# A change to a kernel

A Trainium2 kernel in raw Bass. Each change is traced through the code before it is run; then its result is given, and at the end why.

## The inputs

From the reference program:

~~~python
kernel_name = 'mk_conv_attn_hybrid_d2_conv_nhwc512_r4_12e8d4'
~~~

The reference program's inputs, by name, type and shape:

~~~text
x: float32 [8, 16, 16, 128]
L0_conv_Wf: float32 [128, 16]
L0_conv_bf: float32 [16]
L0_conv_Wg: float32 [128, 16]
L0_conv_bg: float32 [16]
L0_conv_Wh: float32 [128, 16]
L0_conv_bh: float32 [16]
L0_conv_Wv: float32 [16, 128]
L0_conv_bv: float32 [128]
L0_conv_gamma: float32 []
L1_attn_v: float32 [128, 1]
L1_attn_W1: float32 [128, 128]
L1_attn_W2: float32 [128, 128]
L1_attn_W3: float32 [128, 128]
L1_ffn_Wr: float32 [8, 128]
L1_ffn_br: float32 [8]
L1_ffn_W1: float32 [8, 128, 256]
L1_ffn_b1: float32 [8, 256]
L1_ffn_W2: float32 [8, 256, 128]
L1_ffn_b2: float32 [8, 128]
~~~

## The kernel

This version passes the check below.

~~~python
from contextlib import ExitStack
import numpy as np
import concourse.bass as bass
from concourse import mybir
F32 = mybir.dt.float32
BF16 = mybir.dt.bfloat16
F16 = mybir.dt.float16
I32 = mybir.dt.int32
U32 = mybir.dt.uint32
ALU = mybir.AluOpType
ACT = mybir.ActivationFunctionType
AX_X = mybir.AxisListType.X
P = 128
B = 8
S = 256
D = 128
DH = 16
WIN = 5
OLD = WIN - 1
HALF = S // P
TS = 16
TILES = S // TS
E = 8
HID = 256
HH = HID // P
UNITS = E * HH
LEAD = 7
ACC_LAG = 11
W5 = WIN * B
W4 = OLD * B
HCOLS = (S + WIN) * B
B2_STEP = 14
EPS = 1e-5
WS = 64.0
WARM = 384
NODES = 64
NODE_H = (np.log(22.0) - np.log(1e-8)) / (NODES - 1)
def node_constants():
    a = np.exp(np.log(1e-8) + NODE_H * np.arange(NODES)).astype(np.float32)
    h = np.float32(NODE_H)
    return a, h, float(np.sum(float(h) * np.tanh(a.astype(np.float64))))
def shape_constants():
    a, h, _ = node_constants()
    c = np.zeros((P, 2 * P + 1 + E + W4), np.float32)
    c[:, 0:P] = np.eye(P)
    c[0:NODES, P:2 * P] = h * np.float32(WS)
    c[NODES, P:2 * P] = -1.0
    c[0:NODES, 2 * P] = a / 2
    c[:, 2 * P + 1:2 * P + 1 + E] = np.arange(E)
    for j in range(OLD):
        c[:, 2 * P + 1 + E + j * B:2 * P + 1 + E + (j + 1) * B] = np.log(OLD - j) * WS
    return c
def build(nc, x, Wf, bf, Wg, bg, Wh, bh, Wv, bv, gamma, v, W1, W2, W3, Wr, br, F1, b1, F2, b2, consts, out):
    K0 = node_constants()[2]
    x_tok_dram = x.rearrange("b h w c -> b (h w) c").rearrange("b (u p) c -> p (b u) c", p=P)
    out_dram = out.rearrange("b h w c -> b (h w) c")
    with ExitStack() as ctx:
        def sb(name, shape, dt=F32):
            return ctx.enter_context(nc.sbuf_tensor(name, shape, dt))
        def pair(name, shape, dt=F32):
            return [sb(f"{name}{i}", shape, dt) for i in range(2)]
        def sem(name):
            return ctx.enter_context(nc.semaphore(name))
        bank = [ctx.enter_context(nc.psum_tensor(f"bank{i}", [P, 512], F32)) for i in range(8)]
        cst = sb("cst", [P, 2 * P + 1 + E + W4])
        ident = cst[:, 0:P]
        fold_w = cst[:, P:2 * P]
        half_nodes = cst[0:NODES, 2 * P:2 * P + 1]
        iota8 = cst[:, 2 * P + 1:2 * P + 1 + E]
        g_init = cst[:, 2 * P + 1 + E:]
        w1 = sb("w1", [P, D])
        w2 = sb("w2", [P, D])
        w3 = sb("w3", [P, D])
        w13 = sb("w13", [P, D])
        vcol = sb("vcol", [P, 1])
        vrep = sb("vrep", [P, P])
        def parts(name, n):
            return [sb(f"{name}_{i}", [P, n], F16) for i in range(2)]
        w2p, w3p, w13p, vp, nvp, wrp = (parts(n, P if n != "wrp" else E) for n in ("w2p", "w3p", "w13p", "vp", "nvp", "wrp"))
        f1p = parts("f1p", E * HID)
        f1s = sb("f1s", [P, E * HID])
        wfg = sb("wfg", [P, 48])
        wh = sb("wh", [P, DH])
        bfg = sb("bfg", [48, 1])
        bhc = sb("bhc", [DH, 1])
        gam = sb("gam", [DH, 1])
        wv = sb("wv", [DH, P])
        bvc = sb("bvc", [P, 1])
        wr_rows = sb("wr_rows", [E, D])
        wrT = sb("wrT", [P, E])
        brb = sb("brb", [P, E])
        f1 = sb("f1", [P, E, HID])
        f2 = sb("f2", [P, UNITS, D])
        b1_rows = sb("b1_rows", [UNITS, P])
        b1T = sb("b1T", [P, UNITS])
        b2s = sb("b2s", [P, D])
        neghalf = sb("neghalf", [P, HALF])
        x_tok = sb("x_tok", [P, B * HALF, D])
        xT = sb("xT", [P, B, S])
        fT = sb("fT", [DH, B, S])
        gT = sb("gT", [DH, B, S])
        hh = sb("hh", [P, B * HALF, DH])
        nmax = pair("nmax", [P, HALF])
        esum = pair("esum", [P, HALF])
        rsum = pair("rsum", [P, HALF])
        prob = pair("prob", [P, HALF, S])
        probT = pair("probT", [P, HALF, S])
        ctxT = pair("ctxT", [DH, S])
        t1T = sb("t1T", [P, S, B])
        bst = pair("bst", [P, HALF, 6])
        bmv = pair("bmv", [P, HALF, 2])
        bve = pair("bve", [P, HALF])
        brs = pair("brs", [P, HALF])
        bnm = pair("bnm", [P, HALF])
        hn = pair("hn", [P, HALF, D])
        hT = sb("hT", [P, S + WIN, B])
        hp = [sb(f"hp{i}", [P, S + WIN, B], F16) for i in range(2)]
        Tf = pair("Tf", [P, W5])
        Tp = [pair(f"Tp{i}_", [P, W5], F16) for i in range(2)]
        th = pair("th", [P, W5, 2])
        GF = pair("GF", [P, W4])
        Z = pair("Z", [NODES, W4])
        DE = pair("DE", [P, W5, 2])
        CC = pair("CC", [P, W5 + B, 2])
        C16 = pair("C16", [P, B, 2], F16)
        R2 = pair("R2", [P, B], F16)
        yh = sb("yh", [P, B])
        ybuf = pair("ybuf", [P, TS, B])
        t2T = sb("t2T", [P, B, TS])
        acc = pair("acc", [P, D])
        mst = sb("mst", [P, 6])
        mmv = sb("mmv", [P, 2])
        mve = sb("mve", [P, 1])
        mrs = sb("mrs", [P, 1])
        xn = sb("xn", [P, D])
        xnT = [pair(f"xnT{i}_", [P, P], F16) for i in range(2)]
        lg = sb("lg", [P, E])
        top = sb("top", [P, 8])
        topi = sb("topi", [P, 8], U32)
        topf = sb("topf", [P, 8])
        mask0 = sb("mask0", [P, E])
        mask = sb("mask", [P, E])
        dl = sb("dl", [P, E])
        ul = sb("ul", [P, E])
        rl = sb("rl", [P, E])
        u1 = sb("u1", [P, E])
        mask1 = sb("mask1", [P, E])
        negone = sb("negone", [P, 1])
        el = sb("el", [P, E])
        es = sb("es", [P, 1])
        ers = sb("ers", [P, 1])
        rprob = sb("rprob", [P, E])
        r2 = sb("r2", [P, E])
        comb = pair("comb", [P, P])
        combT = sb("combT", [P, P])
        hid = pair("hid", [P, P])
        psA = bank[0:2]
        psS = bank[2:4]
        psH = bank[4]
        psO = bank[5:7]
        psT = bank[7]
        def hidden(k, u):
            return (psA if k >= TILES and u % 2 else [psH] * 2)[0][:, 0:P]
        ld_cst, ld_w, ld_attn, ld_bias, ld_ffn = (sem(n) for n in ("ld_cst", "ld_w", "ld_attn", "ld_bias", "ld_ffn"))
        ld_x = [sem(f"ld_x{g}") for g in range(4)]
        prep = sem("prep")
        b2_zero = sem("b2_zero")
        pads, init = sem("pads"), sem("init")
        xt_ps, xt_sb, xt_sb_act, fg_ps, f_sb, g_sb, hh_ps, hh_sb = (
            sem(n) for n in ("xt_ps", "xt_sb", "xt_sb_act", "fg_ps", "f_sb", "g_sb", "hh_ps", "hh_sb"))
        wt_ps, wt_sb = sem("wt_ps"), sem("wt_sb")
        sc_ps, mx_done, exp_done, rs_done, pn_done = (sem(n) for n in ("sc_ps", "mx_done", "exp_done", "rs_done", "pn_done"))
        pt_ps, pt_sb, cx_ps, cx_sb, o_ps, t1_done = (sem(n) for n in ("pt_ps", "pt_sb", "cx_ps", "cx_sb", "o_ps", "t1_done"))
        tk_ps, bst_done, bmv_done, bve_done, brs_done, bnm_done = (
            sem(n) for n in ("tk_ps", "bst_done", "bmv_done", "bve_done", "brs_done", "bnm_done"))
        hn_done, ht_ps, ht_done = sem("hn_done"), sem("ht_ps"), sem("ht_done")
        h1_done, h2_done = sem("h1_done"), sem("h2_done")
        split, fsplit = sem("split"), sem("fsplit")
        projected = sem("projected")
        t1_ready = sem("t1_ready")
        tf_ready = sem("tf_ready")
        t2_ready = sem("t2_ready")
        score_ready = sem("score_ready")
        th_ready = sem("th_ready")
        crit_ready = sem("crit_ready")
        z_ready = sem("z_ready")
        r1_ready = sem("r1_ready")
        r2_ready = sem("r2_ready")
        g_ready = sem("g_ready")
        f_ready = sem("f_ready")
        y_ready = sem("y_ready")
        yh_ready = sem("yh_ready")
        c_ready = sem("c_ready")
        d_ready = sem("d_ready")
        e_ready = sem("e_ready")
        t2_done, tok_ps, copied, stats, aggr, ve_done, rstd_done, xn_done, xn_ps, xnT_done, xnT2_done, lg_ps = (
            sem(n) for n in ("t2_done", "tok_ps", "copied", "stats", "aggr", "ve_done", "rstd_done", "xn_done",
                             "xn_ps", "xnT_done", "xnT2_done", "lg_ps"))
        lg_done, top_done, topi_done, topf_done, m0_done, mask_done, dl_done, ul_done, rl_done, r2_done, el_done = (
            sem(n) for n in ("lg_done", "top_done", "topi_done", "topf_done", "m0_done", "mask_done", "dl_done",
                             "ul_done", "rl_done", "r2_done", "el_done"))
        u1_done, m1_done = sem("u1_done"), sem("m1_done")
        es_done, ers_done, comb_done, ct_ps, ct_done, b2_ps, b2_done = (
            sem(n) for n in ("es_done", "ers_done", "comb_done", "ct_ps", "ct_done", "b2_ps", "b2_done"))
        prob_done = sem("prob_done")
        up_ps, gelu_done = sem("up_ps"), sem("gelu_done")
        down_ps, acc_done = sem("down_ps"), sem("acc_done")
        stored = sem("stored")
        SPLITS = 4 * 2 + 2 + 2
        block = ctx.enter_context(nc.Block())
        def bc(ap, n=WIN):
            return ap.unsqueeze(1).to_broadcast([P, n, B])
        def in5(ap):
            return ap.rearrange("p (w b) -> p w b", b=B)
        def over_tiles(eng, tile):
            for k in range(TILES):
                tile(k, TS * k, TS, True)
            tile(TILES, TS * TILES, TS, False)
            tile(TILES + 1, TS * (TILES + 1), ACC_LAG, False)
        def experts_step(k, base, i, last):
            j, jb = k - 1, base - TS
            j2, jb2 = k - 2, base - 2 * TS
            has, has2 = j >= 0 and not last, j2 >= 0
            unit = expert = None
            if i >= LEAD and has:
                unit = (j % 2, jb, i - LEAD)
            if i < LEAD and has2:
                unit = (j2 % 2, jb2, i - LEAD + UNITS)
            if i >= ACC_LAG and (i - ACC_LAG) % 2 == 0 and has:
                expert = (j % 2, jb, (i - ACC_LAG) // 2)
            if i < ACC_LAG and (i - ACC_LAG) % 2 == 0 and has2 and (i + TS - ACC_LAG) // 2 < E:
                expert = (j2 % 2, jb2, (i + TS - ACC_LAG) // 2)
            return ((j % 2, jb) if has else None), unit, expert
        @block.sync
        def _(sp):
            sp.dma_start(cst[:, :], consts).then_inc(ld_cst, 16)
            for g in range(4):
                sp.dma_start(x_tok[:, 4 * g:4 * g + 4, :], x_tok_dram[:, 4 * g:4 * g + 4, :]).then_inc(ld_x[g], 16)
            for dst, src in ((w1[:, :], W1), (w2[:, :], W2), (w3[:, :], W3), (vcol[:, :], v)):
                sp.dma_start(dst, src).then_inc(ld_w, 16)
            sp.dma_start(brb[:, :], br.partition_broadcast(P)).then_inc(ld_ffn, 16)
            sp.dma_start(wr_rows[:, :], Wr).then_inc(ld_ffn, 16)
            sp.dma_start(b1_rows[:, :], b1.rearrange("e (u p) -> (e u) p", p=P)).then_inc(ld_ffn, 16)
            sp.wait_ge(b2_zero, 1)
            sp.dma_start(b2s[0:E, :], b2).then_inc(ld_ffn, 16)
            sp.dma_start(f1[:, :, :], F1.rearrange("e d h -> d e h")).then_inc(ld_ffn, 16)
            sp.dma_start(f2[:, :, :], F2.rearrange("e (u p) d -> p (e u) d", p=P)).then_inc(ld_ffn, 16)
            def store(j, base):
                end = base + TS
                sp.wait_ge(acc_done, end)
                sp.wait_ge(b2_done, end)
                sp.dma_start(out_dram[:, base:base + TS, :], acc[j % 2][:, :]).then_inc(stored, 16)
            for j in range(TILES):
                store(j, j * TS)
            sp.wait_ge(stored, (TILES + 1) * TS)
        @block.gpsimd
        def _(pool):
            for t in [hT] + hp:
                pool.memset(t[:, S:S + WIN, :], 0.0).then_inc(pads, 1)
            pool.memset(neghalf[:, :], -0.5).then_inc(pads, 1)
            pool.memset(negone[:, :], -1.0).then_inc(pads, 1)
            pool.dma_start(bhc[:, :], bh.rearrange("(p o) -> p o", o=1)).then_inc(ld_bias, 16)
            pool.dma_start(bvc[:, :], bv.rearrange("(p o) -> p o", o=1)).then_inc(ld_bias, 16)
            pool.dma_start(gam[:, :], gamma.partition_broadcast(DH)).then_inc(ld_bias, 16)
            pool.memset(acc[1][:, :], 0.0).then_inc(stored, TS)
            for t in comb:
                pool.memset(t[:, :], 0.0).then_inc(pads, 1)
            pool.wait_ge(pads, 7)
            for b in range(B):
                pool.wait_ge(bve_done, b + 1)
                pool.tensor_tensor(brs[b % 2][:, :], bve[b % 2][:, :], neghalf[:, :], ALU.pow).then_inc(brs_done, 1)
            pool.tensor_scalar(f1s[:, :], f1[:, :, :].rearrange("p e h -> p (e h)"), WS, None, ALU.mult).then_inc(fsplit, 1)
            pool.wait_ge(fsplit, 1)
            pool.tensor_copy(f1p[0][:, :], f1s[:, :]).then_inc(fsplit, 1)
            pool.wait_ge(fsplit, 2)
            pool.tensor_tensor(f1p[1][:, :], f1s[:, :], f1p[0][:, :], ALU.subtract).then_inc(fsplit, 1)
            def tile(k, base, steps, chain):
                early, _, _ = experts_step(k, base, 0, k > TILES)
                if early:
                    par, jb = early
                    pool.wait_ge(y_ready, jb + TS)
                    t1 = t1T[:, :, :].rearrange("p t b -> p (t b)")[:, jb * B:(jb + TS) * B]
                    pool.tensor_tensor(t2T[:, :, :].rearrange("p b t -> p t b"), in5(t1), ybuf[par][:, :, :], ALU.add
                                       ).then_inc(t2_done, TS)
                    pool.wait_ge(aggr, jb + TS)
                    pool.tensor_scalar(mve[:, :], mmv[:, 1:2], 1.0, EPS, ALU.mult, ALU.add).then_inc(ve_done, TS)
                    pool.wait_ge(ve_done, jb + TS)
                    pool.tensor_tensor(mrs[:, :], mve[:, :], neghalf[:, 0:1], ALU.pow).then_inc(rstd_done, TS)
                    pool.wait_ge(rstd_done, jb + TS)
                    pool.wait_ge(copied, jb + TS)
                    pool.tensor_scalar(xn[:, :], acc[par][:, :], mmv[:, 0:1], mrs[:, 0:1], ALU.subtract, ALU.mult
                                       ).then_inc(xn_done, TS)
                    pool.wait_ge(topi_done, jb + TS)
                    pool.tensor_copy(topf[:, :], topi[:, :]).then_inc(topf_done, TS)
                    pool.wait_ge(topf_done, jb + TS)
                    pool.tensor_scalar(mask0[:, :], iota8, topf[:, 0:1], None, ALU.is_equal).then_inc(m0_done, TS)
                    pool.tensor_scalar(mask1[:, :], iota8, topf[:, 1:2], None, ALU.is_equal).then_inc(m1_done, TS)
                    pool.wait_ge(m0_done, jb + TS)
                    pool.wait_ge(m1_done, jb + TS)
                    pool.tensor_tensor(mask[:, :], mask0[:, :], mask1[:, :], ALU.add).then_inc(mask_done, TS)
                    pool.wait_ge(ul_done, jb + TS)
                    pool.tensor_scalar(u1[:, :], ul[:, :], 1.0, 1.0, ALU.mult, ALU.add).then_inc(u1_done, TS)
                    pool.wait_ge(u1_done, jb + TS)
                    pool.wait_ge(r2_done, jb + TS)
                    pool.tensor_tensor(el[:, :], u1[:, :], r2[:, :], ALU.mult).then_inc(el_done, TS)
                    pool.wait_ge(mask_done, jb + TS)
                    pool.wait_ge(el_done, jb + TS)
                    pool.tensor_tensor(rprob[:, :], el[:, :], mask[:, :], ALU.mult).then_inc(prob_done, TS)
                    pool.wait_ge(es_done, jb + TS)
                    pool.tensor_tensor(ers[:, :], es[:, :], negone[:, :], ALU.pow).then_inc(ers_done, TS)
                    pool.wait_ge(ers_done, jb + TS)
                    pool.wait_ge(prob_done, jb + TS)
                    pool.tensor_scalar(comb[par][:, 0:E], rprob[:, :], ers[:, 0:1], None, ALU.mult).then_inc(comb_done, TS)
            over_tiles(pool, tile)
        @block.scalar
        def _(act):
            act.dma_start(wfg[:, 0:DH], Wf).then_inc(ld_attn, 16)
            act.dma_start(wfg[:, 32:32 + DH], Wg).then_inc(ld_attn, 16)
            act.dma_start(bfg[0:DH, :], bf.rearrange("(p o) -> p o", o=1)).then_inc(ld_attn, 16)
            act.dma_start(bfg[32:32 + DH, :], bg.rearrange("(p o) -> p o", o=1)).then_inc(ld_attn, 16)
            act.dma_start(wh[:, :], Wh).then_inc(ld_attn, 16)
            act.dma_start(wv[:, :], Wv).then_inc(ld_attn, 16)
            for g in (1, 3):
                act.wait_ge(xt_ps, g + 1)
                act.copy(xT[:, 2 * g:2 * g + 2, :].rearrange("p b s -> p (b s)"), bank[g][:, :]).then_inc(xt_sb_act, 1)
            def copy_g(c):
                act.wait_ge(ld_attn, 16 * 6)
                act.wait_ge(fg_ps, c + 1)
                act.activation(gT[:, 2 * c:2 * c + 2, :].rearrange("p b s -> p (b s)"), bank[6 + c % 2][32:32 + DH, :],
                               ACT.Identity, bias=bfg[32:32 + DH, 0:1]).then_inc(g_sb, 1)
            def copy_hh():
                act.wait_ge(hh_ps, 1)
                act.copy(hh[:, :, :].rearrange("p i d -> p (i d)"), bank[4][:, 0:B * HALF * DH]).then_inc(hh_sb, 1)
            def exp_rows(b):
                act.wait_ge(mx_done, b + 1)
                if b >= 2:
                    act.wait_ge(pt_ps, b - 1)
                for u in range(HALF):
                    act.activation(prob[b % 2][:, u, :], bank[b % 2][:, u * S:(u + 1) * S], ACT.Exp,
                                   bias=nmax[b % 2][:, u:u + 1], accum_out=esum[b % 2][:, u:u + 1]).then_inc(exp_done, 1)
            def copy_probT(b):
                act.wait_ge(pt_ps, b + 1)
                if b >= 2:
                    act.wait_ge(cx_ps, b - 1)
                act.copy(probT[b % 2][:, :, :].rearrange("p j n -> p (j n)"), bank[2 + b % 2][:, :]).then_inc(pt_sb, 1)
            def normalise(b):
                act.wait_ge(bnm_done, b + 1)
                act.wait_ge(brs_done, b + 1)
                if b >= 2:
                    act.wait_ge(ht_ps, b - 1)
                for u in range(HALF):
                    act.activation(hn[b % 2][:, u, :], bank[6][:, u * P:(u + 1) * P], ACT.Identity,
                                   bias=bnm[b % 2][:, u:u + 1], scale=brs[b % 2][:, u:u + 1]).then_inc(hn_done, 1)
            def copy_hT(b):
                act.wait_ge(ht_ps, b + 1)
                act.copy(hp[0][:, 0:S, b], bank[7][:, 0:S]).then_inc(h1_done, 1)
                act.copy(hT[:, 0:S, b], bank[7][:, 0:S]).then_inc(ht_done, 1)
            copy_g(0)
            for i in range(B + 4):
                if i < 3:
                    copy_g(i + 1)
                if i < B:
                    exp_rows(i)
                if i == B:
                    act.wait_ge(prep, 2)
                    act.activation(ul[:, :], vrep[:, 0:E], ACT.Gelu)
                if i == 1:
                    copy_hh()
                if 0 <= i - 1 < B:
                    copy_probT(i - 1)
                if 0 <= i - 4 < B:
                    copy_hT(i - 4)
                if 0 <= i - 3 < B:
                    normalise(i - 3)
            def tanh_of_item(p):
                act.activation(Tp[0][p][:, :], psA[p][:, 0:W5], ACT.Tanh, scale=1 / WS).then_inc(t1_ready, 1)
                act.activation(Tf[p][:, :], psA[p][:, 0:W5], ACT.Tanh, scale=1 / WS).then_inc(tf_ready, 1)
            def gelu_of_unit(k, jp, jb, u):
                act.wait_ge(up_ps, jb + u + 1)
                act.activation(hid[u % 2][:, :], hidden(k, u), ACT.Gelu, bias=b1T[:, u:u + 1], scale=1 / WS
                               ).then_inc(gelu_done, 1)
            act.wait_ge(projected, 1)
            tanh_of_item(1)
            act.wait_ge(z_ready, 1)
            act.activation(GF[1][0:NODES, :], Z[1][:, :], ACT.Tanh, bias=half_nodes, scale=half_nodes).then_inc(f_ready, 1)
            def tile(k, base, steps, chain):
                for i in range(steps):
                    first = k == 0 and i == 0
                    n = base + i
                    p = (i - 1) % 2
                    early, unit, _ = experts_step(k, base, i, k > TILES)
                    if chain and not first:
                        act.wait_ge(projected, n + 1)
                        tanh_of_item(p)
                    before = experts_step(k, base, i - 1, False)[1] if i else experts_step(k - 1, base - TS, TS - 1, False)[1]
                    if before and (chain or (k == TILES and i == 0)):
                        gelu_of_unit(k - 1 if i == 0 else k, *before)
                    if early:
                        par, jb = early
                        if i == 8:
                            act.wait_ge(dl_done, jb + TS)
                            act.activation(ul[:, :], dl[:, :], ACT.Tanh, scale=0.5).then_inc(ul_done, TS)
                    if chain and not first:
                        act.wait_ge(score_ready, n)
                        act.activation(th[p][:, 0:W4, 1], psS[p][:, 0:W4], ACT.Tanh, bias=-K0 / 2, scale=0.5 / WS
                                       ).then_inc(th_ready, 1)
                        act.activation(GF[p][:, 0:W4 - B], psS[p][:, B:W4], ACT.Relu, bias=K0 * WS, scale=-1.0
                                       ).then_inc(g_ready, 1)
                        act.wait_ge(th_ready, n)
                        act.activation(Z[p][:, 0:W4 - B], th[p][0:NODES, B:W4, 1], ACT.Abs).then_inc(z_ready, 1)
                    if early and i == 1:
                        act.wait_ge(stats, jb + TS)
                        if k >= 2:
                            act.wait_ge(stored, jb)
                        act.copy(acc[par][:, :], psT[:, 0:P]).then_inc(copied, TS)
                    if early and i == 4:
                        act.wait_ge(xn_ps, jb + TS)
                        act.copy(xnT[0][par][:, :], psT[:, 0:P]).then_inc(xnT_done, TS)
                    if early and i == 8:
                        act.wait_ge(ul_done, jb + TS)
                        act.activation(rl[:, :], ul[:, :], ACT.Identity, bias=1.0, scale=-1.0).then_inc(rl_done, TS)
                    if unit and not chain:
                        gelu_of_unit(k, *unit)
                    if chain and not first:
                        act.wait_ge(z_ready, n + 1)
                        act.wait_ge(g_ready, n + 1)
                        act.activation(GF[p][0:NODES, :], Z[p][:, :], ACT.Tanh, bias=half_nodes, scale=half_nodes).then_inc(f_ready, 1)
            over_tiles(act, tile)
        @block.tensor
        def _(pe):
            pe.wait_ge(ld_cst, 16)
            for g in range(4):
                pe.wait_ge(ld_x[g], 16)
                for c in range(4):
                    mm = pe.transpose(bank[g][:, c * P:(c + 1) * P], x_tok[:, 4 * g + c, :], ident)
                mm.then_inc(xt_ps, 1)
            def project_fg(c):
                pe.wait_ge((xt_sb, xt_sb_act)[c % 2], c // 2 + 1)
                if c == 0:
                    pe.wait_ge(ld_attn, 16 * 6)
                    pe.wait_ge(prep, 1)
                if c >= 2:
                    pe.wait_ge(f_sb, c - 1)
                    pe.wait_ge(g_sb, c - 1)
                pe.matmul(bank[6 + c % 2][0:48, :], wfg[:, :], xT[:, 2 * c:2 * c + 2, :].rearrange("p b s -> p (b s)"),
                          start=True, stop=True).then_inc(fg_ps, 1)
            def project_h():
                pe.wait_ge(xt_sb, 2)
                pe.wait_ge(xt_sb_act, 2)
                for t in range(B * HALF):
                    mm = pe.matmul(bank[4][:, t * DH:(t + 1) * DH],
                                   xT[:, t // HALF, (t % HALF) * P:(t % HALF + 1) * P], wh[:, :], start=True, stop=True)
                mm.then_inc(hh_ps, 1)
                pe.wait_ge(ld_ffn, 16 * 6)
                pe.transpose(bank[5][:, 0:E], wr_rows[:, :], ident[0:E, 0:E])
                pe.transpose(bank[5][:, 64:64 + UNITS], b1_rows[:, :], ident[0:UNITS, 0:UNITS]).then_inc(wt_ps, 1)
            def scores(b):
                pe.wait_ge(f_sb, b // 2 + 1)
                pe.wait_ge(g_sb, b // 2 + 1)
                if b < 2:
                    pe.wait_ge((xt_sb, xt_sb_act)[b], 1)
                if b >= 2:
                    pe.wait_ge(exp_done, 2 * (b - 1))
                for u in range(HALF):
                    mm = pe.matmul(bank[b % 2][:, u * S:(u + 1) * S], fT[:, b, u * P:(u + 1) * P], gT[:, b, :],
                                   start=True, stop=True)
                mm.then_inc(sc_ps, 1)
            def transpose_prob(b):
                pe.wait_ge(pn_done, b + 1)
                if b >= 2:
                    pe.wait_ge(pt_sb, b - 1)
                for j in range(HALF):
                    for u in range(HALF):
                        mm = pe.transpose(bank[2 + b % 2][:, j * S + u * P:j * S + (u + 1) * P],
                                          prob[b % 2][:, u, j * P:(j + 1) * P], ident)
                mm.then_inc(pt_ps, 1)
            def context(b):
                pe.wait_ge(pt_sb, b + 1)
                pe.wait_ge(hh_sb, 1)
                if b >= 1:
                    pe.wait_ge(cx_sb, b)
                for j in range(HALF):
                    mm = pe.matmul(bank[4][0:DH, 0:S], hh[:, HALF * b + j, :], probT[b % 2][:, j, :],
                                   start=(j == 0), stop=(j == HALF - 1))
                mm.then_inc(cx_ps, 1)
            def project_out(b):
                pe.wait_ge(cx_sb, b + 1)
                pe.wait_ge(wt_sb, 1)
                if b >= 1:
                    pe.wait_ge(t1_done, b)
                pe.matmul(bank[5][:, 0:S], wv[:, :], ctxT[b % 2][:, :], start=True, stop=True).then_inc(o_ps, 1)
            def transpose_t1(b):
                pe.wait_ge(t1_done, b + 1)
                if b >= 1:
                    pe.wait_ge(hn_done, 2 * b)
                    pe.wait_ge(bst_done, 2 * b)
                for u in range(HALF):
                    mm = pe.transpose(bank[6][:, u * P:(u + 1) * P], t1T[:, u * P:(u + 1) * P, b], ident)
                mm.then_inc(tk_ps, 1)
            def transpose_h(b):
                pe.wait_ge(hn_done, 2 * (b + 1))
                if b >= 1:
                    pe.wait_ge(ht_done, b)
                    pe.wait_ge(h2_done, b)
                for u in range(HALF):
                    mm = pe.transpose(bank[7][:, u * P:(u + 1) * P], hn[b % 2][:, u, :], ident)
                mm.then_inc(ht_ps, 1)
            project_fg(0)
            for i in range(B + 4):
                if i < 3:
                    project_fg(i + 1)
                if i < B:
                    scores(i)
                if 0 <= i - 3 < B:
                    transpose_t1(i - 3)
                if 0 <= i - 2 < B:
                    context(i - 2)
                if 0 <= i - 4 < B:
                    transpose_h(i - 4)
                if i == 0:
                    project_h()
                if 0 <= i - 1 < B:
                    transpose_prob(i - 1)
                if 0 <= i - 2 < B:
                    project_out(i - 2)
            pe.wait_ge(pads, 3)
            pe.wait_ge(h1_done, B)
            pe.wait_ge(h2_done, B)
            pe.wait_ge(exp_done, 2 * B)
            pe.wait_ge(split, SPLITS)
            PRODUCTS = [(0, 0), (1, 0), (0, 1)]
            ALL_PRODUCTS = PRODUCTS + [(1, 1)]
            def product(out, weight, data, start, stop, which=PRODUCTS):
                for n, (i, j) in enumerate(which):
                    mm = pe.matmul(out, weight[i], data[j], start=(start and n == 0),
                                   stop=(stop and n == len(which) - 1))
                return mm
            w2w, w3w, w13w, vw, nvw = ([t[:, :] for t in w] for w in (w2p, w3p, w13p, vp, nvp))
            def h_parts(k, i, steps):
                return [hp[j][:, k * TS + i:k * TS + i + steps, :].rearrange("p t b -> p (t b)") for j in range(2)]
            product(psA[1][:, 0:W5], w2w, h_parts(0, 0, WIN), True, True).then_inc(projected, 1)
            warm_in = hp[0][:, 0:WARM // B, :].rearrange("p t b -> p (t b)")
            def early_work(i, par, jb):
                if i == 0:
                    pe.wait_ge(t2_done, jb + TS)
                    pe.transpose(psT[:, 0:P], t2T[:, :, :].rearrange("p b t -> p (b t)"), ident).then_inc(tok_ps, TS)
                if i == 3:
                    pe.wait_ge(xn_done, jb + TS)
                    pe.transpose(psT[:, 0:P], xn[:, :], ident).then_inc(xn_ps, TS)
                if i == 5:
                    pe.wait_ge(xnT_done, jb + TS)
                    pe.wait_ge(xnT2_done, jb + TS)
                    for n, (i3, j2) in enumerate(PRODUCTS):
                        mm = pe.matmul(psT[:, 0:E], xnT[j2][par][:, :], wrp[i3][:, :], start=(n == 0),
                                       stop=(n == len(PRODUCTS) - 1))
                    mm.then_inc(lg_ps, TS)
                if i == 11:
                    pe.wait_ge(comb_done, jb + TS)
                    pe.transpose(psT[:, 0:P], comb[par][:, :], ident).then_inc(ct_ps, TS)
                if i == 13:
                    pe.wait_ge(ct_done, jb + TS)
                    pe.matmul(psT[:, 0:P], combT[:, :], b2s[:, :], start=True, stop=True).then_inc(b2_ps, TS)
            def tile(k, base, steps, chain):
                for i in range(steps):
                    first = k == 0 and i == 0
                    n = base + i
                    p = (i - 1) % 2
                    early, unit, _ = experts_step(k, base, i, k > TILES)
                    q = i % 2
                    if chain and not first:
                        relu = [bc(C16[p][:, :, 1]), bc(R2[p][:, :])]
                        pe.wait_ge(r1_ready, n)
                        product(in5(psA[p][:, 0:W5]), w3w, relu, False, False, ALL_PRODUCTS[:2])
                        if k == 0 and i == 1:
                            pe.wait_ge(t2_ready, 1)
                        product(psS[p][:, 0:W4], nvw, [Tp[j][1 - p][:, B:W5] for j in range(2)], True, False)
                        pe.wait_ge(r2_ready, n)
                        product(in5(psA[p][:, 0:W5]), w3w, relu, False, True, ALL_PRODUCTS[2:]).then_inc(projected, 1)
                    if chain:
                        if first:
                            pe.wait_ge(tf_ready, 1)
                        product(psA[q][:, 0:W5], w2w, h_parts(k, i + 1, WIN), True, False)
                    if chain and not first:
                        pe.wait_ge(g_ready, n)
                        pe.wait_ge(f_ready, n)
                        pe.matmul(psS[p][:, 0:W4], fold_w, GF[1 - p][:, :], start=False, stop=False)
                        tanh4 = [Tp[j][p][:, 0:W4] for j in range(2)]
                        pe.wait_ge(t1_ready, n + 1)
                        product(psS[p][:, 0:W4], vw, tanh4, False, False, PRODUCTS[:2])
                    if chain:
                        product(in5(psA[q][:, 0:W5]), w13w, [bc(h) for h in h_parts(k, i, 1)],
                                False, False)
                    if chain and not first:
                        pe.wait_ge(t2_ready, n + 1)
                        product(psS[p][:, 0:W4], vw, tanh4, False, True, PRODUCTS[2:]).then_inc(score_ready, 1)
                    if chain and not first:
                        pe.matmul(psA[p][:, 64:64 + WARM], w2w[0], warm_in, start=True, stop=True)
                    _, before, _ = (experts_step(k, base, i - 1, k > TILES) if i else
                                    experts_step(k - 1, base - TS, TS - 1, k - 1 > TILES))
                    if before and not (k >= TILES and unit):
                        pe.wait_ge(gelu_done, before[1] + before[2] + 1)
                    elif before:
                        pe.wait_ge(gelu_done, before[1] + before[2] + (1 if k == TILES and i == 0 else 0))
                    if unit:
                        jp, jb, u = unit
                        if not before:
                            if k == 1 and u == 0:
                                pe.wait_ge(fsplit, 3)
                            else:
                                pe.wait_ge(gelu_done, jb + u)
                        product(hidden(k, u), [f1p[m][:, u * P:(u + 1) * P] for m in range(2)],
                                [xnT[m][jp][:, :] for m in range(2)], True, True, ALL_PRODUCTS).then_inc(up_ps, 1)
                    if before:
                        jp, jb, u = before
                        e, half = u // HH, u % HH
                        pe.wait_ge(gelu_done, jb + u + 1)
                        if half == 0 and not (k == 1 and e < 2):
                            pe.wait_ge(acc_done, jb + 2 * (e - 2) + 2)
                        mm = pe.matmul(psO[e % 2][:, 0:D], hid[u % 2][:, :], f2[:, u, :],
                                       start=(half == 0), stop=(half == HH - 1))
                        if half == HH - 1:
                            mm.then_inc(down_ps, 2)
                    if early:
                        early_work(i, *early)
            over_tiles(pe, tile)
        @block.vector
        def _(dve):
            def split2(whole, to, done):
                dve.tensor_scalar(to[0][:, :], whole, WS, None, ALU.mult).then_inc(split, 1)
                dve.wait_ge(split, done + 1)
                dve.scalar_tensor_tensor(to[1][:, :], whole, WS, to[0][:, :], ALU.mult, ALU.subtract).then_inc(split, 1)
                return done + 2
            dve.memset(b2s[:, :], 0.0).then_inc(b2_zero, 1)
            dve.memset(wfg[:, DH:32], 0.0).then_inc(prep, 1)
            for g in (0, 2):
                dve.wait_ge(xt_ps, g + 1)
                dve.tensor_copy(xT[:, 2 * g:2 * g + 2, :].rearrange("p b s -> p (b s)"), bank[g][:, :]).then_inc(xt_sb, 1)
            dve.wait_ge(ld_w, 16 * 4)
            dve.tensor_copy(vrep[:, :], vcol[:, 0:1].to_broadcast([P, P])).then_inc(prep, 1)
            dve.tensor_tensor(w13[:, :], w1[:, :], w3[:, :], ALU.add).then_inc(prep, 1)
            def copy_f(c):
                dve.wait_ge(ld_attn, 16 * 6)
                dve.wait_ge(fg_ps, c + 1)
                dve.tensor_scalar(fT[:, 2 * c:2 * c + 2, :].rearrange("p b s -> p (b s)"), bank[6 + c % 2][0:DH, :],
                                  bfg[0:DH, 0:1], None, ALU.add).then_inc(f_sb, 1)
            copy_f(0)
            def split_weights():
                dve.wait_ge(prep, 3)
                done = 0
                for whole, to in ((w2, w2p), (w3, w3p), (w13, w13p), (vrep, vp)):
                    done = split2(whole[:, :], to, done)
                dve.wait_ge(split, done)
                for i in range(2):
                    dve.tensor_scalar(nvp[i][:, :], vp[i][:, :], -1.0, None, ALU.mult).then_inc(split, 1)
                return done + 2
            def row_max(b):
                dve.wait_ge(sc_ps, b + 1)
                if b >= 2:
                    dve.wait_ge(exp_done, 2 * (b - 1))
                dve.tensor_reduce(nmax[b % 2][:, :], bank[b % 2][:, :].rearrange("p (u m) -> p u m", u=HALF),
                                  AX_X, ALU.max, negate=True).then_inc(mx_done, 1)
            def normalise_prob(b):
                dve.wait_ge(exp_done, 2 * (b + 1))
                dve.reciprocal(rsum[b % 2][:, :], esum[b % 2][:, :]).then_inc(rs_done, 1)
                dve.wait_ge(rs_done, b + 1)
                for u in range(HALF):
                    ins = dve.tensor_scalar(prob[b % 2][:, u, :], prob[b % 2][:, u, :], rsum[b % 2][:, u:u + 1], None,
                                            ALU.mult)
                ins.then_inc(pn_done, 1)
            def context(b):
                dve.wait_ge(ld_bias, 16 * 3)
                dve.wait_ge(cx_ps, b + 1)
                if b >= 2:
                    dve.wait_ge(o_ps, b - 1)
                dve.tensor_scalar(ctxT[b % 2][:, :], bank[4][0:DH, 0:S], bhc[:, 0:1], gam[:, 0:1], ALU.add, ALU.mult
                                  ).then_inc(cx_sb, 1)
            def residual(b):
                dve.wait_ge(o_ps, b + 1)
                dve.scalar_tensor_tensor(t1T[:, :, b], bank[5][:, 0:S], bvc[:, 0:1], xT[:, b, :], ALU.add, ALU.add
                                         ).then_inc(t1_done, 1)
            def moments(b):
                dve.wait_ge(tk_ps, b + 1)
                for u in range(HALF):
                    dve.bn_stats(bst[b % 2][:, u, :], bank[6][:, u * P:(u + 1) * P]).then_inc(bst_done, 1)
                dve.wait_ge(bst_done, 2 * (b + 1))
                if b >= 2:
                    dve.wait_ge(bnm_done, b - 1)
                for u in range(HALF):
                    ins = dve.bn_aggr(bmv[b % 2][:, u, :], bst[b % 2][:, u, :])
                ins.then_inc(bmv_done, 1)
                dve.wait_ge(bmv_done, b + 1)
                if b >= 2:
                    dve.wait_ge(brs_done, b - 1)
                dve.tensor_scalar(bve[b % 2][:, :], bmv[b % 2][:, :, 1], EPS, None, ALU.add).then_inc(bve_done, 1)
            def shift(b):
                dve.wait_ge(brs_done, b + 1)
                if b >= 2:
                    dve.wait_ge(hn_done, 2 * (b - 1))
                dve.scalar_tensor_tensor(bnm[b % 2][:, :], bmv[b % 2][:, :, 0], -1.0, brs[b % 2][:, :], ALU.mult,
                                         ALU.mult).then_inc(bnm_done, 1)
            def second_part_h(b):
                dve.wait_ge(ht_ps, b + 1)
                dve.wait_ge(h1_done, b + 1)
                dve.wait_ge(ht_done, b + 1)
                dve.tensor_tensor(hp[1][:, 0:S, b], bank[7][:, 0:S], hp[0][:, 0:S, b], ALU.subtract).then_inc(h2_done, 1)
            def initial_state():
                for q in range(2):
                    dve.memset(th[q][:, :, 0], 0.0).then_inc(init, 1)
                    dve.memset(th[q][:, W4:W5, 1], 1.0).then_inc(init, 1)
                    dve.memset(CC[q][:, :, :], 0.0).then_inc(init, 1)
                    dve.memset(GF[q][NODES:P, :], 0.0).then_inc(init, 1)
                    dve.memset(Z[q][:, :], 1.0).then_inc(z_ready if q == 1 else init, 1)
                dve.memset(C16[0][:, :, :], 0.0).then_inc(r1_ready, 1)
                dve.memset(R2[0][:, :], 0.0).then_inc(r2_ready, 1)
            for i in range(B + 4):
                if i < 3:
                    copy_f(i + 1)
                if i < B:
                    row_max(i)
                if 0 <= i - 3 < B:
                    moments(i - 3)
                if 0 <= i - 2 < B:
                    context(i - 2)
                if i < B:
                    normalise_prob(i)
                if 0 <= i - 3 < B:
                    shift(i - 3)
                if 0 <= i - 2 < B:
                    residual(i - 2)
                if 0 <= i - 4 < B:
                    second_part_h(i - 4)
                if i == 0:
                    done = split_weights()
                if i == 1:
                    dve.wait_ge(wt_ps, 1)
                    dve.tensor_copy(wrT[:, :], bank[5][:, 0:E]).then_inc(prep, 1)
                    dve.tensor_copy(b1T[:, :], bank[5][:, 64:64 + UNITS]).then_inc(wt_sb, 1)
                    dve.wait_ge(prep, 4)
                    split2(wrT[:, :], wrp, done)
                if i == B + 1:
                    initial_state()
            dve.wait_ge(init, 9)
            dve.tensor_copy(GF[1][NODES:P, :], g_init[NODES:P, :]).then_inc(g_ready, 1)
            dve.wait_ge(tf_ready, 1)
            dve.wait_ge(t1_ready, 1)
            dve.tensor_tensor(Tp[1][1][:, :], Tf[1][:, :], Tp[0][1][:, :], ALU.subtract).then_inc(t2_ready, 1)
            dve.wait_ge(ht_done, B)
            dve.tensor_copy(ybuf[0][:, 0, :], hT[:, 0, :]).then_inc(y_ready, 1)
            for side, ready in ((0, d_ready), (1, e_ready)):
                dve.tensor_scalar(DE[0][:, :, side].rearrange("p (w b) -> p w b", b=B), bc(hT[:, 0, :]), 0.5, None,
                                  ALU.mult).then_inc(ready, 1)
            def early_work(i, par, jb):
                n = jb + TS
                if i == 1:
                    dve.wait_ge(tok_ps, n)
                    dve.bn_stats(mst[:, :], psT[:, 0:P]).then_inc(stats, TS)
                if i == 2:
                    dve.wait_ge(stats, n)
                    dve.bn_aggr(mmv[:, :], mst[:, :]).then_inc(aggr, TS)
                if i == 5:
                    dve.wait_ge(xnT_done, n)
                    dve.tensor_tensor(xnT[1][par][:, :], psT[:, 0:P], xnT[0][par][:, :], ALU.subtract
                                      ).then_inc(xnT2_done, TS)
                if i == 6:
                    dve.wait_ge(lg_ps, n)
                    dve.scalar_tensor_tensor(lg[:, :], psT[:, 0:E], 1 / WS, brb[:, :], ALU.mult, ALU.add
                                             ).then_inc(lg_done, TS)
                    dve.wait_ge(lg_done, n)
                    dve.max(top[:, :], lg[:, :]).then_inc(top_done, TS)
                if i == 7:
                    dve.wait_ge(top_done, n)
                    dve.max_index(topi[:, :], top[:, :], lg[:, :]).then_inc(topi_done, TS)
                    dve.tensor_scalar(dl[:, :], lg[:, :], top[:, 0:1], None, ALU.subtract).then_inc(dl_done, TS)
                if i == 9:
                    dve.wait_ge(rl_done, n)
                    dve.reciprocal(r2[:, :], rl[:, :]).then_inc(r2_done, TS)
                if i == 10:
                    dve.wait_ge(el_done, n)
                    dve.reduce_sum(es[:, :], el[:, :], AX_X).then_inc(es_done, TS)
                if i == 12:
                    dve.wait_ge(ct_ps, n)
                    dve.tensor_copy(combT[:, :], psT[:, 0:P]).then_inc(ct_done, TS)
                if i == B2_STEP:
                    dve.wait_ge(b2_ps, n)
                    dve.wait_ge(acc_done, jb + 2 * ((i - ACC_LAG + 1) // 2))
                    dve.tensor_tensor(acc[par][:, :], acc[par][:, :], psT[:, 0:P], ALU.add).then_inc(b2_done, TS)
            def mix(p, a, b, out=None):
                flat = [t[:, a:b, :].rearrange("p c two -> p (c two)") for t in (out or CC[p], th[p], DE[p])]
                return dve.tensor_tensor_scan(flat[0], flat[1], flat[2], 0.0, ALU.mult, ALU.add)
            def halves(to, frm, side, by):
                return dve.scalar_tensor_tensor(DE[to][:, :, side].rearrange("p (w b) -> p w b", b=B),
                                                CC[frm][:, B:W5 + B, 1].rearrange("p (w b) -> p w b", b=B), by,
                                                bc(yh[:, :]), ALU.mult, ALU.add)
            def add_expert(par, jb, e):
                dve.wait_ge(down_ps, jb + 2 * (e + 1))
                if e == 0:
                    dve.wait_ge(comb_done, jb + TS)
                    dve.wait_ge(copied, jb + TS)
                else:
                    dve.wait_ge(acc_done, jb + 2 * e)
                if e == (B2_STEP + 1 - ACC_LAG) // 2:
                    dve.wait_ge(b2_done, jb + TS)
                dve.scalar_tensor_tensor(acc[par][:, :], psO[e % 2][:, 0:D], comb[par][:, e:e + 1], acc[par][:, :],
                                         ALU.mult, ALU.add).then_inc(acc_done, 2)
            def tile(k, base, steps, chain):
                for i in range(steps):
                    n = base + i
                    p, q = (i - 1) % 2, i % 2
                    early, _, expert = experts_step(k, base, i, k > TILES)
                    if chain and not (k == 0 and i == 0):
                        dve.wait_ge(tf_ready, n + 1)
                        dve.tensor_tensor(Tp[1][p][:, :], Tf[p][:, :], Tp[0][p][:, :], ALU.subtract
                                          ).then_inc(t2_ready, 1)
                        if not (k == 0 and i == 1):
                            dve.wait_ge(c_ready, n - 1)
                            dve.wait_ge(yh_ready, n - 1)
                            halves(p, q, 0, -0.5).then_inc(d_ready, 1)
                            halves(p, q, 1, 0.5).then_inc(e_ready, 1)
                    if early:
                        early_work(i, *early)
                    if not (chain and not (k == 0 and i == 0)):
                        if expert:
                            add_expert(*expert)
                    else:
                        dve.wait_ge(th_ready, n)
                        dve.wait_ge(d_ready, n)
                        dve.wait_ge(e_ready, n)
                        mix(p, 0, B, C16[q]).then_inc(r1_ready, 1)
                        mix(p, 0, B).then_inc(crit_ready, 1)
                        attended = CC[p][:, 0:B, 1]
                        dve.wait_ge(crit_ready, n)
                        dve.wait_ge(r1_ready, n + 1)
                        dve.scalar_tensor_tensor(R2[q][:, :], attended, 0.0, C16[q][:, :, 1], ALU.max, ALU.subtract
                                                 ).then_inc(r2_ready, 1)
                        h = hT[:, n, :]
                        y = ybuf[k % 2][:, i, :]
                        dve.scalar_tensor_tensor(y, attended, 0.0, h, ALU.max, ALU.add
                                                 ).then_inc(y_ready, 1)
                        mix(p, B, W5).then_inc(c_ready, 1)
                        dve.wait_ge(y_ready, n + 1)
                        dve.tensor_scalar(yh[:, :], y, 0.5, None, ALU.mult).then_inc(yh_ready, 1)
                        if expert:
                            add_expert(*expert)
            over_tiles(dve, tile)
_INS = ["x", "L0_conv_Wf", "L0_conv_bf", "L0_conv_Wg", "L0_conv_bg", "L0_conv_Wh", "L0_conv_bh", "L0_conv_Wv",
        "L0_conv_bv", "L0_conv_gamma", "L1_attn_v", "L1_attn_W1", "L1_attn_W2", "L1_attn_W3", "L1_ffn_Wr",
        "L1_ffn_br", "L1_ffn_W1", "L1_ffn_b1", "L1_ffn_W2", "L1_ffn_b2"]
def kernel(**inputs):
    import numpy as _np
    import concourse.bacc as _bacc
    from concourse import mybir as _mybir
    from concourse.bass_utils import run_bass_kernel_spmd as _run
    nc = _bacc.Bacc("TRN2", target_bir_lowering=False, num_devices=1)
    arrays, args = {}, []
    for name in _INS:
        a = _np.ascontiguousarray(inputs[name])
        arrays[f"in_{name}_dram"] = a
        args.append(nc.dram_tensor(f"in_{name}_dram", a.shape, _mybir.dt.from_np(a.dtype), kind="ExternalInput").ap())
    c = shape_constants()
    arrays["shape_constants_dram"] = c
    args.append(nc.dram_tensor("shape_constants_dram", c.shape, F32, kind="ExternalInput").ap())
    args.append(nc.dram_tensor("out_0_dram", (8, 16, 16, 128), F32, kind="ExternalOutput").ap())
    build(nc, *args)
    r = _run(nc, [arrays], core_ids=[0])
    return r.results[0]["out_0_dram"]
~~~

## The check

Each version is built for the chip and then run in the instruction-level simulator with its race detector on. The run must end, and the outputs must be finite and agree with the reference within bounds. A version can fail by a data race, a semaphore race, a deadlock, NaN or inf, wrong values, a read of memory that it has not written, or a refusal by the build. The simulator fills memory that was never written with NaN and refuses most reads of bytes that still belong to an earlier tile. The race detector takes semaphore waits and drains, with what follows from them, as order. Queue order serves between TensorE's matmuls and transposes, except in the row-tile case below; on another engine it does not order a compute instruction's write after an earlier compute instruction's read, whatever the distance. It also counts as data races, when nothing orders them, two engines on one PSUM bank and 32-partition quadrant, reads included; two matmuls from different row tiles of one tiling mode into one bank and quadrant; and two Pool instructions in which different Q7 cores both read or both write the same 16 partitions, the cores being counted from each operand's start partition. A wait on an engine's compute instruction covers its earlier compute instructions. Most reads of SBUF or PSUM bytes last written under another tensor's name are refused, padding included.

## Change 1, to the kernel above

~~~diff
--- before.py
+++ after.py
@@ -33,6 +33,7 @@
 EPS = 1e-5
 WS = 64.0
 WARM = 384
+WARM_ATTN = 256
 NODES = 64
 NODE_H = (np.log(22.0) - np.log(1e-8)) / (NODES - 1)
 def node_constants():
@@ -146,6 +147,7 @@
         u1 = sb("u1", [P, E])
         mask1 = sb("mask1", [P, E])
         negone = sb("negone", [P, 1])
+        ones16 = sb("ones16", [P, WARM_ATTN], F16)
         el = sb("el", [P, E])
         es = sb("es", [P, 1])
         ers = sb("ers", [P, 1])
@@ -165,6 +167,7 @@
         ld_x = [sem(f"ld_x{g}") for g in range(4)]
         prep = sem("prep")
         b2_zero = sem("b2_zero")
+        warm_set = sem("warm_set")
         pads, init = sem("pads"), sem("init")
         xt_ps, xt_sb, xt_sb_act, fg_ps, f_sb, g_sb, hh_ps, hh_sb = (
             sem(n) for n in ("xt_ps", "xt_sb", "xt_sb_act", "fg_ps", "f_sb", "g_sb", "hh_ps", "hh_sb"))
@@ -255,6 +258,7 @@
             sp.wait_ge(stored, (TILES + 1) * TS)
         @block.gpsimd
         def _(pool):
+            pool.memset(ones16[:, :], 1.0).then_inc(warm_set, 1)
             for t in [hT] + hp:
                 pool.memset(t[:, S:S + WIN, :], 0.0).then_inc(pads, 1)
             pool.memset(neghalf[:, :], -0.5).then_inc(pads, 1)
@@ -434,6 +438,10 @@
                 for c in range(4):
                     mm = pe.transpose(bank[g][:, c * P:(c + 1) * P], x_tok[:, 4 * g + c, :], ident)
                 mm.then_inc(xt_ps, 1)
+            def idle_products(to):
+                for _ in range(2):
+                    pe.matmul(to[:, 0:WARM_ATTN], ones16[:, 0:P], ones16[:, :], start=True, stop=True)
+            pe.wait_ge(warm_set, 1)
             def project_fg(c):
                 pe.wait_ge((xt_sb, xt_sb_act)[c % 2], c // 2 + 1)
                 if c == 0:
@@ -461,6 +469,7 @@
                     pe.wait_ge((xt_sb, xt_sb_act)[b], 1)
                 if b >= 2:
                     pe.wait_ge(exp_done, 2 * (b - 1))
+                idle_products(bank[b % 2])
                 for u in range(HALF):
                     mm = pe.matmul(bank[b % 2][:, u * S:(u + 1) * S], fT[:, b, u * P:(u + 1) * P], gT[:, b, :],
                                    start=True, stop=True)
@@ -469,6 +478,7 @@
                 pe.wait_ge(pn_done, b + 1)
                 if b >= 2:
                     pe.wait_ge(pt_sb, b - 1)
+                idle_products(bank[2 + b % 2])
                 for j in range(HALF):
                     for u in range(HALF):
                         mm = pe.transpose(bank[2 + b % 2][:, j * S + u * P:j * S + (u + 1) * P],
@@ -479,6 +489,7 @@
                 pe.wait_ge(hh_sb, 1)
                 if b >= 1:
                     pe.wait_ge(cx_sb, b)
+                idle_products(bank[4])
                 for j in range(HALF):
                     mm = pe.matmul(bank[4][0:DH, 0:S], hh[:, HALF * b + j, :], probT[b % 2][:, j, :],
                                    start=(j == 0), stop=(j == HALF - 1))
@@ -488,12 +499,14 @@
                 pe.wait_ge(wt_sb, 1)
                 if b >= 1:
                     pe.wait_ge(t1_done, b)
+                idle_products(bank[5])
                 pe.matmul(bank[5][:, 0:S], wv[:, :], ctxT[b % 2][:, :], start=True, stop=True).then_inc(o_ps, 1)
             def transpose_t1(b):
                 pe.wait_ge(t1_done, b + 1)
                 if b >= 1:
                     pe.wait_ge(hn_done, 2 * b)
                     pe.wait_ge(bst_done, 2 * b)
+                idle_products(bank[6])
                 for u in range(HALF):
                     mm = pe.transpose(bank[6][:, u * P:(u + 1) * P], t1T[:, u * P:(u + 1) * P, b], ident)
                 mm.then_inc(tk_ps, 1)
@@ -502,6 +515,7 @@
                 if b >= 1:
                     pe.wait_ge(ht_done, b)
                     pe.wait_ge(h2_done, b)
+                idle_products(bank[7])
                 for u in range(HALF):
                     mm = pe.transpose(bank[7][:, u * P:(u + 1) * P], hn[b % 2][:, u, :], ident)
                 mm.then_inc(ht_ps, 1)
~~~

### Trace

**Step 1. The hunks in order.**
- Constant `WARM_ATTN = 256`.
- New SBUF tensor `ones16`, shape [128, 256] F16, 512 bytes per partition.
- New semaphore `warm_set`.
- On Pool, a memset of `ones16` to 1.0 placed first, incrementing `warm_set` by 1.
- On TensorE, `idle_products(to)`: two matmuls into `to[:, 0:256]`, followed by one `pe.wait_ge(warm_set, 1)`.
- Six calls: `scores` (banks 0/1), `transpose_prob` (banks 2/3), `context` (bank 4), `project_out` (bank 5), `transpose_t1` (bank 6), `transpose_h` (bank 7).

**Step 2. Is the new operand legal and written?** `ones16[:, 0:P]` is a 128×128 stationary operand and `ones16[:, :]` a 128×256 moving one, both F16 in SBUF. The output is [128, 256] fp32, 1024 bytes per partition, inside one 2 KiB bank. The memset covers all 256 columns on 128 partitions. `pe.wait_ge(warm_set, 1)` runs after the sixteen x transposes and before the loop that calls `idle_products`, so every read follows the write. `ones16` has no other writer.

**Step 3. Does the Pool or semaphore side change?** `warm_set` has one increment and one wait, both of value 1. The memset is Pool's first instruction and waits for nothing, so TensorE cannot block there for ever. `pads` still gets 3+1+1+2 = 7 increments, and `pe.wait_ge(pads, 3)` sees the same increments in the same order. The following Pool memsets write other tensors. Large tensors (nine of about 8 KiB, plus some smaller) come to roughly 120 KiB per partition, so 512 more bytes fit, and one semaphore more fits too.

**Step 4. `scores`, banks 0 and 1.** The idle call follows all waits. At b=0, bank 0 last held x transposes read by `dve.tensor_copy(xT...)`; `xt_sb >= 1` closes that read. At b=1, bank 1 was read by ScalarE for g=1, and `xt_sb_act >= 1` closes it. At b=4 (bank 0), the readers of b=2 are `row_max(2)` and `exp_rows(2)`. `exp_done >= 2*(4-1) = 6` counts both halves of b=0, 1 and 2, and `exp_rows(2)` waited for `mx_done >= 3`, so the maximum is covered too. At b=7, `exp_done >= 12` covers b=5 the same way. The real matmuls cover columns 0:512 on all partitions, so the idle footprint is a subset of theirs.

**Step 5. Does the idle product leak into the scores?** Each real score matmul has `start=True`, which overwrites its own columns. The first one clears the bank's bits, and the second writes columns 256:512 with its own start. The idle groups end with `stop=True` and leave nothing open. The ones product (128.0) in columns 0:256 is replaced before `sc_ps` rises.

**Step 6. Row tiles: can queue order fail between idle and real product?** The idle product has K=128; the scores and `project_out` have K=16 at partition 0. The check excepts different row tiles of one tiling mode. A full-height tile and a tile at row 0 are not two row tiles of one mode, and they share the first row group, so they cannot be disjoint concurrent tiles. The Trainium skill states that matmuls start and complete in program order, with only weight loads pulled ahead. The same holds in reverse order for bank-neighbouring products. This pair is the least usual thing in the change, but nothing printed makes it a conflict.

**Step 7. `transpose_prob`, banks 2 and 3.** At b=0 (trip i=1), bank 2 held x transposes read by VectorE. `project_h` at i=0 had waited for `xt_sb >= 2` and `xt_sb_act >= 2`, which closes banks 2 and 3. At b=5 (bank 3), `pt_sb >= 4` covers `copy_probT(3)`. The transposes then write all 512 columns on all partitions.

**Step 8. Do transposes overwrite the idle data or add to it?** `transpose` carries no visible flag. In the passing code `project_fg(2)` leaves set bits in bank 6, quadrants 0 and 1, and `transpose_t1(0)` writes over those columns with correct results; likewise bank 2 is rewritten by transposes whose earlier fp32 transposes set the bits. An adding transpose would already give wrong values there, so it overwrites.

**Step 9. `context`, bank 4: a footprint that really grows.** The real product writes only partitions 0:16, quadrant 0; the idle one writes all four quadrants. Who reads quadrants 1 to 3 of bank 4? Only `copy_hh`, of the `project_h` output. `context` has `pe.wait_ge(hh_sb, 1)` before the idle call. For b=1 `cx_sb >= 1` covers VectorE's read for b=0; for b=7 it is `cx_sb >= 7`. The next user, `hidden` in the tile phase, is TensorE again and overwrites with `start`. The real j=0 matmul starts quadrant 0 afresh, so partitions 0:16 are correct and the rest are never read before that.

**Step 10. `project_out`, bank 5.** At b=0 the bank held the `wr_rows` and `b1_rows` transposes; the two VectorE copies end with `wt_sb`, whose wait covers the earlier copy as well. At b=3, `t1_done >= 3` covers `residual(2)`. The real product writes columns 0:256 on 128 partitions, the idle footprint exactly.

**Step 11. `transpose_t1`, bank 6.** At b=0 (i=3), `project_fg(2)` had filled bank 6, read by `copy_f(2)` and `copy_g(2)`. `t1_done >= 1` follows `copy_f(2)` on VectorE. For ScalarE: `residual(0)` needs `o_ps`, which needs `context(0)`, which needs `pt_sb >= 1`; `copy_probT(0)` stands after `copy_g(2)` in ScalarE's trip i=1. Both reads are closed. At b=4, `hn_done >= 8` and `bst_done >= 8` cover b=3. The footprint is the same columns 0:256.

**Step 12. `transpose_h`, bank 7.** At b=0 (i=4), the earlier readers are `copy_f(3)` and `copy_g(3)` of trip i=2. `hn_done >= 2` needs `normalise(0)` at ScalarE trip 3, after `copy_g(3)`, and that needs `bnm_done` from VectorE trip 3, after `copy_f(3)`. At b=7, `ht_done >= 7` and `h2_done >= 7` cover both readers.

**Step 13. Weighing.** Every idle write comes after the waits guarding its bank, and its columns are overwritten before being read, or are never read. The riskiest access is the 128-partition write to bank 4 in `context`, closed by `pe.wait_ge(hh_sb, 1)` with `pe.wait_ge(cx_sb, b)`. A small doubt remains over K=128 next to K=16 in one bank. The forecast is a pass.

Verdict before the run: it passes the check (chance of passing: 92 in 100).

### Result

The version passed the check. It also gave the right result on a Trainium2 chip.

## Why change 1 passed

A near version failed with a data race:

~~~text
PsumBankConflict: PSUM bank conflict (core 0): DVE READ(bank5) and the earlier PE WRITE(bank5) both use PSUM bank 5, partitions 0-31, and nothing orders them: the earlier instruction is PE instruction #74 and engine DVE is only synchronized with PE instructions through #53.
Prior Instruction I-4344 :  PE Matmult out=[dt.float32@bank5_set+256:[[512, 128], [1, 256]]] in=[dt.float16@ones16_set:[[256, 128], [1, 256]], dt.float16@ones16_set:[[256, 128], [1, 128]]] start_tensor_calc=True stop_tensor_calc=True tile_size=(128, 128) tile_position=(0, 0) 
[cut]
~~~

From that version to this one (the hunks that bear on the fault; 4 others are left out):

~~~diff
--- before.py
+++ after.py
@@ -439,4 +439,8 @@
                     mm = pe.transpose(bank[g][:, c * P:(c + 1) * P], x_tok[:, 4 * g + c, :], ident)
                 mm.then_inc(xt_ps, 1)
+            def idle_products(to):
+                for _ in range(2):
+                    pe.matmul(to[:, 0:WARM_ATTN], ones16[:, 0:P], ones16[:, :], start=True, stop=True)
+            pe.wait_ge(warm_set, 1)
             def project_fg(c):
                 pe.wait_ge((xt_sb, xt_sb_act)[c % 2], c // 2 + 1)
@@ -493,4 +500,5 @@
                 if b >= 1:
                     pe.wait_ge(t1_done, b)
+                idle_products(bank[5])
                 pe.matmul(bank[5][:, 0:S], wv[:, :], ctxT[b % 2][:, :], start=True, stop=True).then_inc(o_ps, 1)
             def transpose_t1(b):
@@ -507,28 +516,20 @@
                     pe.wait_ge(ht_done, b)
                     pe.wait_ge(h2_done, b)
+                idle_products(bank[7])
                 for u in range(HALF):
                     mm = pe.transpose(bank[7][:, u * P:(u + 1) * P], hn[b % 2][:, u, :], ident)
                 mm.then_inc(ht_ps, 1)
-            def idle_products(n):
-                for _ in range(n):
-                    pe.matmul(bank[5][:, WARM_ATTN:2 * WARM_ATTN], ones16[:, 0:P], ones16[:, :], start=True, stop=True)
-            pe.wait_ge(warm_set, 1)
             project_fg(0)
             for i in range(B + 4):
-                idle_products(2)
                 if i < 3:
                     project_fg(i + 1)
                 if i < B:
                     scores(i)
-                idle_products(2)
                 if 0 <= i - 3 < B:
                     transpose_t1(i - 3)
-                idle_products(2)
                 if 0 <= i - 2 < B:
                     context(i - 2)
-                idle_products(2)
                 if 0 <= i - 4 < B:
                     transpose_h(i - 4)
-                idle_products(2)
                 if i == 0:
                     project_h()
~~~

Bank 5 is the tightest place. Before the tile phase VectorE reads it in the `wrT` and `b1T` copies and in `residual`. The new `idle_products(bank[5])` stands after `pe.wait_ge(wt_sb, 1)` and `pe.wait_ge(t1_done, b)`, so each such read is finished before TensorE writes the bank again. The real product then starts afresh on the same columns 0:256 and 128 partitions.

The near version wrote `bank[5][:, WARM_ATTN:2 * WARM_ATTN]` at fixed points of the loop with no wait of its own. Its columns 256:512 are disjoint from what VectorE reads. The message still reports a bank conflict, and the PSUM page makes the unit bank × quadrant, not address.

The message does not name the read. Counting TensorE's transposes and matmuls from 1, #53 is the last matmul of `scores(1)` and #74 is the idle pair just before `context(0)`. VectorE learns of #53 through `row_max(1)`, so the read is likely one of the two copies after `wt_ps`; `residual(0)` would have waited for a later product. TensorE first waits for `wt_sb` in `project_out(0)`, after #74. The version shown puts its idle writes to bank 5 behind that wait.

The trace in hindsight. The forecast was right. Step 10 decided it: it names the two VectorE copies, `wt_sb` and, for b=3, `t1_done >= 3`, the order that the near version lacked. Steps 4, 7, 11 and 12 recount correctly.

Step 9 has one false phrase: "Only `copy_hh`" reads quadrants 1 to 3 of bank 4. `gelu_of_unit` also reads them through `hidden`, after a fresh starting product, so its conclusion stands.

Step 8 rests on inference from the passing code; the PSUM page does not state the flag of an fp32 transpose. The pass and the right chip result settle that doubt for this kernel, and the K=128 beside K=16 doubt of step 6 too.

To carry over. When dummy matmuls are added to keep TensorE busy, check every other engine's reads of the target bank and quadrant, not of the columns: the write must stand behind the waits that free that bank.
